# A change to a kernel

A Trainium2 kernel in raw Bass. Each change is traced through the code before it is run; then its result is given, and at the end why.

## The inputs

From the reference program:

~~~python
kernel_name = 'mk_recurrent_d2_jaxref_r4_4bec4d'
~~~

The reference program's inputs, by name, type and shape:

~~~text
L0_attn_out: float32 [4, 1024, 256]
L0_attn_W_write: float32 [256, 256]
L0_attn_W_read: float32 [256, 256]
L0_attn_W_alpha: float32 [2, 256]
L0_attn_W_beta: float32 [2, 256]
L0_attn_A_log: float32 [2]
L0_attn_dt_bias: float32 [2]
L0_ffn_Wr1: float32 [256, 64]
L0_ffn_br1: float32 [64]
L0_ffn_Wr2: float32 [64, 8]
L0_ffn_br2: float32 [8]
L0_ffn_Ws1: float32 [256, 1024]
L0_ffn_bs1: float32 [1024]
L0_ffn_Ws2: float32 [1024, 256]
L0_ffn_bs2: float32 [256]
L0_ffn_We1: float32 [8, 256, 1024]
L0_ffn_be1: float32 [8, 1024]
L0_ffn_We2: float32 [8, 1024, 256]
L0_ffn_be2: float32 [8, 256]
L1_attn_in_proj_w: float32 [1024, 256]
L1_attn_conv_w: float32 [512, 1, 4]
L1_attn_conv_b: float32 [512]
L1_attn_x_proj_w: float32 [48, 512]
L1_attn_dt_proj_w: float32 [512, 16]
L1_attn_dt_proj_b: float32 [512]
L1_attn_A_log: float32 [512, 16]
L1_attn_D_skip: float32 [512]
L1_attn_out_proj_w: float32 [256, 512]
L1_ffn_w1_w: float32 [1024, 256]
L1_ffn_w1_s: float32 [1024]
L1_ffn_w2_w: float32 [1024, 256]
L1_ffn_w2_s: float32 [1024]
L1_ffn_h1_w: float32 [1024, 1024]
L1_ffn_h1_s: float32 [1024]
L1_ffn_h2_w: float32 [1024, 1024]
L1_ffn_h2_s: float32 [1024]
L1_ffn_w3_w: float32 [256, 1024]
L1_ffn_w3_s: float32 [256]
~~~

## The kernel

This version passes the check below. Parts that the changes do not touch are left out, as marked.

~~~python
from contextlib import ExitStack
import concourse.bass as bass
from concourse import mybir
F32 = mybir.dt.float32
U32 = mybir.dt.uint32
I32 = mybir.dt.int32
FR = mybir.dt.float32r
ALU = mybir.AluOpType
ACT = mybir.ActivationFunctionType
AX = mybir.AxisListType
P = 128
B, T, D = 4, 1024, 256
NT = B * T // P
NB = B * T // 512
NSEQ = T // P
# ... lines 16 to 23 stand in the diff
def program(nc, x, wwT, wrT, wab, alog0, dtb0, wr1, br1, wr2, br2, w1a, b1a, w2a, b2a,
            inT, convw, convb, xpT, dpT, dpb, alog1, dsk, opT,
            fch, f1s, f2s, g1s, g2s, f3s, out):
    with ExitStack() as ctx:
        sem = lambda n: ctx.enter_context(nc.semaphore(n))
        pb = [ctx.enter_context(nc.psum_tensor(f"pb{i}", [P, 512], F32)) for i in range(8)]
        base = (nc.sbuf_base + 31) // 32 * 32
        at = [base]
        def sbt(name, shape, dt=F32):
            n = 4
            for k in shape[1:]:
                n *= k
            t = nc.alloc_sbuf_tensor_at(name, shape, dt, offset=at[0])
            at[0] = (at[0] + n + 31) // 32 * 32
            assert at[0] <= nc.sbuf_usable_end, (name, at[0])
            return t
        ident = sbt("ident", [P, P])
        flag = sbt("flag", [1, 8], I32)
        low_end = at[0]
        utri = sbt("utri", [P, P])
        ones = sbt("ones", [P, P])
# ... lines 45 to 47 left out
        eid = sbt("eid", [1, 24], I32)
        zt = sbt("zt", [P, D])
        bot = at[0]
        XNT = sbt("XNT", [P, 2, NT * P])
# ... lines 52 to 62 left out
        def meet(e, k):
            e.drain().then_inc(s_stage, 1)
            e.wait_ge(s_stage, 5 * k)
        wv = sbt("wv", [P, 2, D])
        wr = sbt("wr", [P, 2, D])
        wb = sbt("wb", [P, 2, 4])
# ... lines 69 to 75 left out
        S = sbt("S", [P, 2, B, P])
# ... lines 77 to 90 left out
        a_pe = Count(sem("a_pe"), ["mk", "gate", "cum"])
        a_dve = Count(sem("a_dve"), ["zt", "mk", "rnmax", "rn", "e1", "beta", "nbeta", "l0", "l1", "soft", "g0", "g1", "cum", "tl", "bec"])
        a_act = Count(sem("a_act"), ["rn", "e", "ab", "abe", "abl", "al", "ec", "ced", "tail"])
        g_pe = [Count(sem(f"g_pe{h}"), ["rkT", "z", "kk", "MT", "kq", "rkdT", "wkT", "v", *levels, "nW", "vn", "o", "S"]) for h in range(2)]
        g_dve = [Count(sem(f"g_dve{h}"), ["rk", "zz", "mx", "mn", "M", "iT", "D0", "D", "wkd", "wkt", "vs", *levels, "vn", "S"]) for h in range(2)]
# ... lines 96 to 104 left out
        def gfree(name, n, h):
# ... lines 106 to 108 left out
            n0, was = k // len(uses), uses[k % len(uses)]
# ... lines 110 to 119 left out
        def sp_a(e):
# ... lines 121 to 124 left out
            e.dma_start(wb[:], wab.rearrange("(k p) e -> p k e", p=P)).then_inc(s_wa, 16)
# ... lines 126 to 132 left out
            for u in range(NU):
                e.dma_start(xg[u * 512:(u + 1) * 512, :].rearrange("(a p) d -> p a d", p=P),
                            zt[:].rearrange("p (a m) -> p a m", a=1).to_broadcast([P, 4, D])).then_inc(s_xgz, 16)
# ... lines 136 to 151 left out
        def pool_a(e):
# ... lines 153 to 158 left out
            for l in range(7):
                w = 1 << l
                nq = P // (2 * w)
                m_ = mask[:, l, :].rearrange("p (q a) -> p q a", a=2 * w)
# ... lines 163 to 333 left out
                    e.tensor_tensor(S[:, h, :, :], four(gbank("S", n, h)), S[:, h, :, :], ALU.add).then_inc(g_dve[h].sem, 1)
# ... lines 335 to 408 left out
        def pe_a(e):
# ... lines 410 to 431 left out
            for n in range(NSEQ):
# ... lines 433 to 486 left out
                for l in range(1, 7):
                    for h in range(2):
                        W, bk = TB[h], gbank(f"P{l}", n, h)
                        if l == 1:
                            e.wait_ge(*g_act[h].at("MT", n))
                            e.wait_ge(*g_dve[h].at("D", n))
                        else:
                            e.wait_ge(*g_dve[h].at(f"D{l - 1}", n))
# ... lines 495 to 498 left out
                    for h in range(2):
# ... lines 500 to 503 left out
                        if l < 6:
                            bk = gbank(f"D{l}", n, h)
                            e.wait_ge(*gfree(f"D{l}", n, h))
# ... lines 507 to 545 left out
                for b2 in range(2):
                    bk = gbank("y", n, b2)
                    e.wait_ge(*gfree("y", n, b2))
# ... lines 549 to 554 left out
            e.wait_ge(s_tot, 1)
            e.wait_ge(s_res, 4 * NSEQ)
            e.matmul(pb[0][0:1, 0:1], tot[:], ones[:, 0:1], start=True, stop=True).then_inc(s_totp, 1)
        at[0] = bot + 32768
        ACC = sbt("ACC", [P, NT, D])
        xh0 = at[0]
# ... lines 561 to 578 stand in the diff
        idx = sbt("idx", [P, NT, 8], U32)
        idf = sbt("idf", [P, NT, 8])
        io = sbt("io", [P, 8])
        ej = sbt("ej", [P, 24])
        eji = sbt("eji", [P, 24], U32)
        jf = sbt("jf", [P, 24])
# ... lines 585 to 599 stand in the diff
        WB.append([sbt("W1h1", [P, 2, 1024], FR), sbt("W1l1", [P, 2, 1024], FR), sbt("W2h1", [P, 8, D], FR), sbt("W2l1", [P, 8, D], FR)])
# ... lines 601 to 614 stand in the diff
        GA = [(sbt(f"ya{i}", [P, D]), sbt(f"yb{i}", [P, D])) for i in range(7)]
        at[0] = bot
        xr = [(sbt(f"xr{i}", [P, 4, D]), sbt(f"sr{i}", [P, 4, D])) for i in range(2)]
        xo = [sbt(f"xo{i}", [P, 4, D]) for i in range(2)]
        assert at[0] <= bot + 32768
        at[0] = moe0
        xt = [sbt(f"xt{i}", [P, 2, 512]) for i in range(2)]
        s_wr, s_rows, s_xr, s_yo, s_x2 = sem("s_wr"), [sem(f"s_rows{i}") for i in range(3)], [sem(f"s_xr{i}") for i in range(2)], [sem(f"s_yo{i}") for i in range(2)], sem("s_x2")
        s_w1, s_w2, s_bu, s_tm = sem("s_w1"), sem("s_w2"), [sem(f"s_bu{i}") for i in range(2)], [sem(f"s_tm{i}") for i in range(2)]
# ... lines 624 to 644 stand in the diff
        def wbank(*key):
            return pb[wuse[key] % 4]
# ... lines 647 to 658 stand in the diff
        def sp_b(e):
# ... lines 660 to 729 stand in the diff
            e.tensor_tensor(gt[:], lg, r2b[:].rearrange("p (a f) -> p a f", a=1).to_broadcast([P, NT, 8]), ALU.add).then_inc(R, 1)
            e.wait_ge(*r_dve.at("gt"))
# ... lines 732 to 809 stand in the diff
                e.dma_start(rows[q % 3][:], xrow[:, 2 * q:2 * q + 2, :]).then_inc(s_rows[q % 3], 16)
            rsx = nc.sync.alloc_register("expert")
            for g in range(NU):
                if g == 0:
                    e.wait_ge(s_h, 8 * (NB - 1))
                    for i in range(3):
                        e.wait_ge(s_sct[i], 64 * len(range(i, 16, 3)))
                if g < 2:
                    e.dma_start(TM[g][:], xg[g * 512:(g + 1) * 512, :].rearrange("(a p) d -> p a d", p=P)).then_inc(s_tm[g], 16)
# ... lines 819 to 824 stand in the diff
                e.dma_start(rview[1], w2a[v].rearrange("a (k p) e -> p (a k) e", p=P)).then_inc(s_w2, 16)
                e.dma_start(BU[g % 2][:], b1a[:, v, :].rearrange("p a i -> p (a i)")).then_inc(s_bu[g % 2], 16)
                if g >= 1 and g + 1 < NU:
# ... lines 828 to 841 stand in the diff
                    for s_ in (sl1, sl2):
                        e.indirect_dma_start(xg[:, :], off(s_, 2 * q + j), rows[q % 3][:, j, :], None).then_inc(s_sct[q % 3], 16)
        def act_units(e):
            for q in range(len(steps)):
                u, it = steps[q]
                g = u - NB
                bias = b1s[:, 0, it:it + 1] if g < 0 else BU[g % 2][:, it:it + 1]
                e.wait_ge(s_h, q + 1)
                if q >= 2:
                    e.wait_ge(s_hl, q - 1)
                if g >= 0 and it == 0:
                    e.wait_ge(s_bu[g % 2], 16 * (g // 2 + 1))
                e.activation(HF[q % 2][:], wbank("h", q)[:], ACT.Silu, bias=bias).then_inc(s_hf, 1)
                if q >= 4:
                    e.wait_ge(s_ob, q - 3)
                e.wait_ge(s_hf, q + 1)
                e.activation(HH[q % 4][0][:], HF[q % 2][:], ACT.Copy).then_inc(s_hh, 1)
                if it in (5, 6) and 0 <= g + 1 < NU:
                    c = it - 5
                    e.wait_ge(s_trn, 2 * (g + 1) + c + 1)
                    if g >= 1:
                        e.wait_ge(s_h, 8 * (u - 1) + 8)
# ... lines 864 to 885 stand in the diff
                if q >= 4:
                    e.wait_ge(s_ob, q - 3)
                e.tensor_tensor(HH[q % 4][1][:], HF[q % 2][:], HH[q % 4][0][:].bitcast(F32), ALU.subtract).then_inc(s_hl, 1)
# ... lines 889 to 899 stand in the diff
                        e.tensor_tensor(l_[:], rview[m], h_[:].bitcast(F32), ALU.subtract).then_inc(s_split, 1)
                if 0 <= g1 < NU and it in (5, 6):
# ... lines 902 to 921 stand in the diff
                            e.wait_ge(s_split, 2)
                    else:
                        xh_, xl_ = [XTH[g % 2][:, k, :] for k in range(2)], [XTL[g % 2][:, k, :] for k in range(2)]
                        if it == 0:
                            e.wait_ge(s_split, 4 * (g + 1) + 2)
                            e.wait_ge(s_xtl, 2 * g + 2)
                    bk = wbank("h", q)
                    e.wait_ge(*wfree("h", q))
# ... lines 930 to 936 left out
                    if it in (5, 6) and 0 <= g + 1 < NU:
# ... lines 938 to 940 left out
                        e.wait_ge(*wfree("t", g + 1, c))
                        for j in range(4):
                            t = e.transpose(bk[:, j * P:(j + 1) * P], TM[(g + 1) % 2][:, j, c * P:(c + 1) * P], ident[:])
                        t.then_inc(s_trn, 1)
                if q >= LAG:
                    q0 = q - LAG
                    u, it = steps[q0]
                    ob = obank(u)
# ... lines 949 to 956 stand in the diff
                        for j in range(2):
                            c_ = slice((2 * b2 + j) * P, (2 * b2 + j + 1) * P)
                            for m, (ht, wt_) in enumerate(((hh, W2h), (hl, W2h), (hh, W2l))):
# ... lines 960 to 965 stand in the diff
                e.dma_start(xr[q][1][:], sd[:, 4 * q:4 * q + 4, :]).then_inc(s_xr[q], 16)
            for q in range(8):
                sl = slice(4 * q, 4 * q + 4)
                e.wait_ge(f_x2, q + 1)
                if q < 6:
                    e.dma_start(xr[q % 2][0][:], xv[:, 4 * q + 8:4 * q + 12, :]).then_inc(s_xr[q % 2], 16)
                    e.dma_start(xr[q % 2][1][:], sd[:, 4 * q + 8:4 * q + 12, :]).then_inc(s_xr[q % 2], 16)
                e.dma_start(x2d[:, sl, :], ACC[:, sl, :]).then_inc(s_x2, 16)
                if q >= 1:
                    e.wait_ge(f_xt, 2 * q)
                    e.dma_start(xnd[q - 1], xt[(q - 1) % 2][:]).then_inc(s_xnd[(q - 1) % 2], 16)
            e.wait_ge(f_xt, 16)
            e.dma_start(xnd[7], xt[1][:]).then_inc(s_xnd[1], 16)
            e.wait_ge(s_x2, 16 * 8)
            e.wait_ge(s_xnd[0], 64)
            e.wait_ge(s_xnd[1], 64)
        def pool_close(e):
            for n in range(NT):
                i = n % 7
                if n >= 7:
                    e.wait_ge(f_add, 2 * (n - 6))
                e.indirect_dma_start(GA[i][0][:], None, yg[:, :], off(sl1, n)).then_inc(s_ga[i], 16)
                e.indirect_dma_start(GA[i][1][:], None, yg[:, :], off(sl2, n)).then_inc(s_ga[i], 16)
        def dve_close(e):
            def add_up(q):
                sl = slice(4 * q, 4 * q + 4)
                for n in range(4 * q, 4 * q + 4):
                    e.wait_ge(s_ga[n % 7], 32 * (n // 7 + 1))
                    e.scalar_tensor_tensor(out=ACC[:, n, :], in0=GA[n % 7][0][:], scalar=p1[:, n:n + 1], in1=ACC[:, n, :],
                                           op0=ALU.mult, op1=ALU.add).then_inc(f_add, 1)
                    e.wait_ge(f_add, 2 * n + 1)
                    e.scalar_tensor_tensor(out=ACC[:, n, :], in0=GA[n % 7][1][:], scalar=p2[:, n:n + 1], in1=ACC[:, n, :],
                                           op0=ALU.mult, op1=ALU.add).then_inc(f_add, 1)
                e.wait_ge(f_silu, q + 1)
                e.wait_ge(s_xr[q % 2], 32 * (q // 2 + 1))
                e.tensor_tensor(ACC[:, sl, :], ACC[:, sl, :], xr[q % 2][1][:], ALU.mult).then_inc(f_mul, 1)
                e.wait_ge(f_mul, q + 1)
                e.tensor_tensor(ACC[:, sl, :], ACC[:, sl, :], xr[q % 2][0][:], ALU.add).then_inc(f_x2, 1)
                e.wait_ge(f_x2, q + 1)
                for j in range(4):
                    e.bn_stats(bnst[:, (4 * q + j) % 8, :], ACC[:, 4 * q + j, :]).then_inc(f_bn, 1)
# ... lines 1007 to 1010 left out
                e.tensor_scalar(rstd[:, sl], mv[:, sl, 1], 1e-5, None, ALU.add).then_inc(f_var, 1)
            add_up(0)
            for q in range(8):
# ... lines 1014 to 1016 left out
                e.reciprocal(rstd[:, 4 * q:4 * q + 4], rstd[:, 4 * q:4 * q + 4]).then_inc(f_rec, 1)
# ... lines 1018 to 1020 left out
                for j in range(4):
                    n = 4 * q + j
                    e.tensor_scalar(xo[q % 2][:, j, :], ACC[:, n, :], mv[:, n, 0:1], rstd[:, n:n + 1], ALU.subtract, ALU.mult).then_inc(f_nrm, 1)
        def act_close(e):
            def silu(q):
                sl = slice(4 * q, 4 * q + 4)
                e.wait_ge(f_add, 8 * q + 8)
                e.activation(ACC[:, sl, :], ACC[:, sl, :], ACT.Silu).then_inc(f_silu, 1)
                e.wait_ge(f_var, q + 1)
                e.activation(rstd[:, sl], rstd[:, sl], ACT.Sqrt).then_inc(f_std, 1)
            silu(0)
            for q in range(8):
                if q < 7:
                    silu(q + 1)
                for c in range(2):
                    e.wait_ge(f_tp, 2 * q + c + 1)
                    if q >= 2:
                        e.wait_ge(s_xnd[q % 2], 16 * (q // 2))
                    e.activation(xt[q % 2][:, c, :], pb[(2 * q + c) % 8][:], ACT.Copy).then_inc(f_xt, 1)
        def pe_close(e):
            for q in range(8):
                e.wait_ge(f_nrm, 4 * q + 4)
                for c in range(2):
                    k = 2 * q + c
                    if k >= 8:
                        e.wait_ge(f_xt, k - 7)
                    for j in range(4):
                        t = e.transpose(pb[k % 8][:, j * P:(j + 1) * P], xo[q % 2][:, j, c * P:(c + 1) * P], ident[:])
                    t.then_inc(f_tp, 1)
        HS, HF_, HH_, HO, FSHIFT = 4.0, 4.2, 6.6, 7.6, 4.0
        at[0] = low_end
# ... lines 1052 to 1180 left out
        for kind, blk, i in order:
# ... lines 1182 to 1215 left out
        def tfree(*key):
            if tuse[key] < 3:
                return s_wf, 80
            was, blk, i = tkeys[tuse[key] - 3]
# ... lines 1220 to 1238 left out
        def sp_c(e):
# ... lines 1240 to 1255 left out
            def high(n):
                if n + 4 < NB * NCH:
                    e.wait_ge(*chunk_done(n))
                    e.dma_start(WH[n % 4][:].bitcast(F32), fhd[(n + 4) % NCH]).then_inc(s_wh[n % 4], 16)
# ... lines 1260 to 1341 left out
        def dve_c(e):
# ... lines 1343 to 1350 left out
            for kind, blk, i in order:
                if kind == "cv":
                    x_ = xc[i % 2]
# ... lines 1354 to 1377 left out
                elif kind == "u":
# ... lines 1379 to 1382 left out
                    for c in range(2):
                        h_ = abank(n, c)
# ... lines 1385 to 1426 left out
        def act_c(e):
# ... lines 1428 to 1430 left out
            for kind, blk, i in order:
                if kind == "in":
                    x_ = xc[i % 2]
# ... lines 1434 to 1513 left out
                elif kind == "fin":
                    for b2 in range(2):
                        g2 = GG[:, 2 * b2:2 * b2 + 2, :]
                        e.wait_ge(*f_dve.at(f"sc{b2}", blk))
                        e.activation(g2, g2, ACT.Silu).then_inc(f_act.sem, 1)
        def pe_c(e):
# ... lines 1520 to 1537 left out
            for kind, blk, i in order:
# ... lines 1539 to 1569 left out
                elif kind == "op":
                    e.wait_ge(*p_yg.at(1, blk))
                    for b2 in range(2):
                        bk = wk("op", blk, b2)
                        e.wait_ge(*wkfree("op", blk, b2))
# ... lines 1575 to 1637 left out
                            if part == 1:
                                t.then_inc(s_lr, 1)
                    t.then_inc(f_pe.sem, 1)
        block = ctx.enter_context(nc.Block())
        @block.sync
        def _(e):
# ... lines 1644 to 1698 stand in the diff
    f1 = "L1_ffn_"
    t = lambda w: I[f1 + w].T.reshape(-1, 128, I[f1 + w].shape[0] // 128, 128).transpose(0, 2, 1, 3)
    w1, w2, h1, h2, w3 = (t(w) for w in ("w1_w", "w2_w", "h1_w", "h2_w", "w3_w"))
    out = []
    for q in range(4):
        out.append([w[k, 2 * q + j] for j in range(2) for w in (w1, w2) for k in range(2)])
# ... lines 1705 to 1710 left out
def kernel(**inputs):
# ... lines 1712 to 1714 left out
    I = {k: np.asarray(v) for k, v in inputs.items()}
    c = np.ascontiguousarray
    pk = lambda a, k: c(a.reshape(k, 128).T)
    a0, f0, a1, f1 = "L0_attn_", "L0_ffn_", "L1_attn_", "L1_ffn_"
    arr = {
# ... lines 1720 to 1722 left out
        "wab": c(np.concatenate([I[a0 + "W_beta"], I[a0 + "W_alpha"]], 0).T),
        "alog0": c(I[a0 + "A_log"]),
        "dtb0": c(I[a0 + "dt_bias"]),
        "wr1": c(I[f0 + "Wr1"]),
        "br1": c(I[f0 + "br1"].reshape(64, 1)),
        "wr2": c(I[f0 + "Wr2"]),
        "br2": c(I[f0 + "br2"]),
# ... lines 1730 to 1736 stand in the diff
        "xpT": c(I[a1 + "x_proj_w"].T),
        "dpT": c(I[a1 + "dt_proj_w"].T),
        "dpb": pk(I[a1 + "dt_proj_b"], 4),
        "alog1": c(I[a1 + "A_log"].reshape(4, 128, 16).transpose(1, 0, 2)),
        "dsk": pk(I[a1 + "D_skip"], 4),
        "opT": c(I[a1 + "out_proj_w"].T),
        "fch": ffn_chunks(I, c),
# ... lines 1744 to 1752 left out
~~~

## The check

Each version is built for the chip and then run in the instruction-level simulator with its race detector on. The run must end, and the outputs must be finite and agree with the reference within bounds. A version can fail by a data race, a semaphore race, a deadlock, NaN or inf, wrong values, a read of memory that it has not written, or a refusal by the build. The simulator fills memory that was never written with NaN and refuses most reads of bytes that still belong to an earlier tile. The race detector takes semaphore waits and drains, with what follows from them, as order. Queue order serves between TensorE's matmuls and transposes, except in the row-tile case below; on another engine it does not order a compute instruction's write after an earlier compute instruction's read, whatever the distance. It also counts as data races, when nothing orders them, two engines on one PSUM bank and 32-partition quadrant, reads included; two matmuls from different row tiles of one tiling mode into one bank and quadrant; and two Pool instructions in which different Q7 cores both read or both write the same 16 partitions, the cores being counted from each operand's start partition. A wait on an engine's compute instruction covers its earlier compute instructions. Most reads of SBUF or PSUM bytes last written under another tensor's name are refused, padding included.

## Change 1, to the kernel above

~~~diff
--- before.py
+++ after.py
@@ -16,8 +16,8 @@
 NCH = 22
 NU = 23
 class Count:
-    def __init__(self, sem, steps):
-        self.sem, self.place, self.n = sem, {s: i + 1 for i, s in enumerate(steps)}, len(steps)
+    def __init__(self, sem, steps, base=0):
+        self.sem, self.place, self.n = sem, {s: base + i + 1 for i, s in enumerate(steps)}, len(steps)
         assert len(self.place) == self.n
     def at(self, name, rnd=0):
         return self.sem, rnd * self.n + self.place[name]
@@ -561,18 +561,13 @@
         XH = sbt("XH", [P, 2, NT * P], FR)
         XL = sbt("XL", [P, 2, NT * P], FR)
         b1s = sbt("b1s", [P, 9, 8])
-        ww = sbt("ww", [P, NT, 9])
+        b2sh = sbt("b2sh", [P, 1, D])
         p1 = sbt("p1", [P, NT])
         p2 = sbt("p2", [P, NT])
         sl1 = sbt("sl1", [P, NT], U32)
         sl2 = sbt("sl2", [P, NT], U32)
         moe0 = at[0]
-        r1 = sbt("r1", [P, 2, 64])
-        r1b = sbt("r1b", [64, 1])
-        r2 = sbt("r2", [64, 8])
-        r2b = sbt("r2b", [P, 8])
-        b2s = sbt("b2s", [9, D])
-        hr = [sbt(f"hr{i}", [64, 512]) for i in range(2)]
+        at[0] = bot
         gt = sbt("gt", [P, NT, 8])
         mx = sbt("mx", [P, NT])
         top8 = sbt("top8", [P, NT, 8])
@@ -585,15 +580,14 @@
         m1 = sbt("m1", [P, NT, 8])
         m2 = sbt("m2", [P, NT, 8])
         ms = sbt("ms", [P, NT, 8])
-        pos = sbt("pos", [P, NT, 8])
-        rtot = sbt("rtot", [P, NT, 8])
+        cnts = sbt("cnts", [P, 2, NT, 8])
+        pos, rtot = cnts[:, 0], cnts[:, 1]
         cin = sbt("cin", [P, NT, 8])
         uc = sbt("uc", [P, 8])
         ui = sbt("ui", [P, 8])
         sf = sbt("sf", [P, NT])
         ioi = sbt("ioi", [P, 8], U32)
-        w2w = sbt("w2w", [P, NT, 8])
-        wT = sbt("wT", [9, NT, P])
+        assert at[0] <= bot + 32768
         at[0] = bot
         WB = [[sbt("W1h0", [P, 2, 1024], FR), sbt("W1l0", [P, 2, 1024], FR), sbt("W2h0", [P, 8, D], FR), sbt("W2l0", [P, 8, D], FR)]]
         at[0] = moe0
@@ -601,14 +595,24 @@
         raw = [sbt(f"raw{i}", [P, 2048]) for i in range(2)]
         HF = [sbt(f"HF{i}", [P, 512]) for i in range(2)]
         HH = [(sbt(f"HH{i}", [P, 512], FR), sbt(f"HL{i}", [P, 512], FR)) for i in range(4)]
+        moe1 = at[0]
+        at[0] -= 4 * 4096
+        r1 = sbt("r1", [P, 2, 64])
+        r1b = sbt("r1b", [64, 1])
+        r2 = sbt("r2", [64, 8])
+        r2b = sbt("r2b", [P, 8])
+        hr = [sbt(f"hr{i}", [64, 512]) for i in range(2)]
+        assert at[0] <= moe1
+        at[0] = moe1
         rows = [sbt(f"rows{i}", [P, 2, D]) for i in range(3)]
-        XTH, XTL, TM, BU = [], [], [], []
+        XTH, XTL, TM, BU, B2U = [], [], [], [], []
         for i in range(2):
             at[0] = xh0 + i * 16384
             XTH.append(sbt(f"XTH{i}", [P, 2, 512], FR))
             XTL.append(sbt(f"XTL{i}", [P, 2, 512], FR))
             TM.append(sbt(f"TM{i}", [P, 4, D]))
             BU.append(sbt(f"BU{i}", [P, 8]))
+            B2U.append(sbt(f"B2U{i}", [P, 1, D]))
         at[0] = xh0 + 32768
         YO = [sbt(f"YO{i}", [P, 4, D]) for i in range(2)]
         at[0] = xh0 + 32768 + 16384
@@ -624,21 +628,24 @@
         s_sct, s_ga, s_xnd = [sem(f"s_sct{i}") for i in range(3)], [sem(f"s_ga{i}") for i in range(7)], [sem(f"s_xnd{i}") for i in range(2)]
         s_xh, s_xl, s_iota, s_r1, s_relu, s_r2 = (sem(n) for n in ("s_xh", "s_xl", "s_iota", "s_r1", "s_relu", "s_r2"))
         r_dve = Count(sem("r_dve"), ["io", "gt", "mx", "sub", "sum", "rec", "gate", *[f"top{n}" for n in range(NT)], *[f"ix{n}" for n in range(NT)],
-                                     "idf", "pd", "p1a", "p1", "p2", "wa", "wb", "m1", "m2", "ms", "rtot", *[f"scan{x}" for x in range(8)],
+                                     "idf", "pd", "m1", "m2", "ms", "p1a", "p1", "p2", "cnts", *[f"scan{x}" for x in range(8)],
                                      *[f"uc{x}" for x in range(8)], "ui", "jf", "ej0", *[f"ej{x}" for x in range(1, 8)], "eid", "ub",
-                                     "pos0", "pos1", "pos2", "pos", "f1m", "f1", "sl1", "f2m", "f2", "sl2", "wa1", "wb1", "wab", "ww"])
+                                     "pos0", "pos1", "pos2", "pos", "f1m", "f1", "sl1", "f2m", "f2", "sl2"])
         r_act = Count(sem("r_act"), ["exp", "p2"])
-        s_cnt8, s_wTp, s_wT, s_b2p, s_b2 = (sem(n) for n in ("s_cnt8", "s_wTp", "s_wT", "s_b2p", "s_b2"))
+        s_cnt8, s_b2u = sem("s_cnt8"), [sem(f"s_b2u{i}") for i in range(2)]
         s_h, s_hf, s_hh, s_hl, s_ob = (sem(n) for n in ("s_h", "s_hf", "s_hh", "s_hl", "s_ob"))
-        s_split, s_trn, s_xth, s_xtl, s_acc, s_yoc = (sem(n) for n in ("s_split", "s_trn", "s_xth", "s_xtl", "s_acc", "s_yoc"))
+        s_split, s_trn, s_xth, s_xtl, s_yoc = (sem(n) for n in ("s_split", "s_trn", "s_xth", "s_xtl", "s_yoc"))
         f_bn, f_var, f_std, f_rec, f_nrm = (sem(n) for n in ("f_bn", "f_var", "f_std", "f_rec", "f_nrm"))
         f_add, f_silu, f_mul, f_x2, f_tp, f_xt = (sem(n) for n in ("f_add", "f_silu", "f_mul", "f_x2", "f_tp", "f_xt"))
         units = [(-1, blk) for blk in range(NB)] + [(g, 0) for g in range(NU)]
         steps = [(u, it) for u in range(len(units)) for it in range(8)]
         LAG = 2
+        CNT = 12
         wuse = {}
         for q, (u, it) in enumerate(steps):
             wuse["h", q] = len(wuse)
+            if q == CNT:
+                wuse["c",] = len(wuse)
             if it in (5, 6) and 0 <= u + 1 - NB < NU:
                 wuse["t", u + 1 - NB, it - 5] = len(wuse)
         wkeys = list(wuse)
@@ -647,12 +654,14 @@
         def wfree(*key):
             was = wkeys[wuse[key] - 4] if wuse[key] >= 4 else None
             if was is None:
-                return s_b2, NT // 2
+                return s_relu, NB
+            if was[0] == "c":
+                return r_dve.at("cnts")
             return (s_hf, was[1] + 1) if was[0] == "h" else (s_xtl, 2 * was[1] + was[2] + 1)
         def obank(u):
             return pb[4:6] if u % 2 == 0 else pb[6:8]
         def wslot(u):
-            return 0 if u < NB else (u - NB + 1) % 2
+            return 1 if u < NB else (u - NB) % 2
         bcn = lambda ap, f=8: ap[:].rearrange("p (n a) -> p n a", a=1).to_broadcast([P, NT, f])
         rview = [raw[m][:].rearrange("p (k e) -> p k e", k=(2, 8)[m]) for m in range(2)]
         off = lambda t_, n: bass.IndirectOffsetOnAxis(ap=t_[:, n:n + 1], axis=0)
@@ -660,70 +669,60 @@
             e.dma_start(r1[:], wr1.rearrange("(k p) e -> p k e", p=P)).then_inc(s_wr, 16)
             e.dma_start(r1b[:], br1).then_inc(s_wr, 16)
             e.dma_start(r2[:], wr2).then_inc(s_wr, 16)
+            e.dma_start(rview[0], w1a[0].rearrange("(k p) e -> p k e", p=P)).then_inc(s_w1, 16)
+            e.dma_start(rview[1], w2a[0].rearrange("(k p) e -> p k e", p=P)).then_inc(s_w2, 16)
             e.dma_start(r2b[:], br2.partition_broadcast(P)).then_inc(s_wr, 16)
-            e.dma_start(b2s[:], b2a).then_inc(s_wr, 16)
             e.dma_start(b1s[:], b1a).then_inc(s_wr, 16)
+            e.dma_start(b2sh[:], b2a[:, 0:1, :]).then_inc(s_wr, 16)
         def pool_b(e):
             e.iota(ioi[:], pattern=[[1, 8]], base=0, channel_multiplier=0).then_inc(s_iota, 1)
             e.iota(eji[:], pattern=[[1, 24]], base=0, channel_multiplier=0).then_inc(s_iota, 1)
         def act_b(e):
-            for q in range(NB):
+            def high(q):
                 sl = slice(q * 512, (q + 1) * 512)
                 e.activation(XH[:, :, sl], XNT[:, :, sl], ACT.Copy).then_inc(s_xh, 1)
+            high(0)
+            high(1)
             e.wait_ge(s_wr, 96)
             for blk in range(NB):
                 e.wait_ge(s_r1, blk + 1)
                 if blk >= 2:
                     e.wait_ge(s_r2, blk - 1)
-                e.activation(hr[blk % 2][:], pb[blk % 6][0:64, :], ACT.Relu, bias=r1b[:, 0:1]).then_inc(s_relu, 1)
+                e.activation(hr[blk % 2][:], pb[blk % 4][0:64, :], ACT.Relu, bias=r1b[:, 0:1]).then_inc(s_relu, 1)
+                if blk + 2 < NB:
+                    high(blk + 2)
             e.wait_ge(*r_dve.at("sub"))
             e.activation(gt[:], gt[:], ACT.Exp).then_inc(r_act.sem, 1)
-            e.wait_ge(*r_dve.at("pd"))
-            e.activation(p2[:], p2[:], ACT.Exp, scale=0.5).then_inc(r_act.sem, 1)
-            for q in range(8):
-                e.wait_ge(s_wTp, q + 1)
-                e.activation(wT[:, 4 * q:4 * q + 4, :], pb[q % 6][0:9, :].rearrange("p (a m) -> p a m", a=4), ACT.Copy).then_inc(s_wT, 1)
-            for q in range(NT // 2):
-                e.wait_ge(s_b2p, q + 1)
-                e.activation(ACC[:, 2 * q:2 * q + 2, :], pb[q % 8][:].rearrange("p (a m) -> p a m", a=2), ACT.Copy).then_inc(s_b2, 1)
         def pe_b(e):
+            def hidden(blk):
+                if blk >= 4:
+                    e.wait_ge(s_relu, blk - 3)
+                for k in range(2):
+                    t = e.matmul(pb[blk % 4][0:64, :], r1[:, k, :], XNT[:, k, blk * 512:(blk + 1) * 512], start=(k == 0), stop=(k == 1))
+                t.then_inc(s_r1, 1)
             e.wait_ge(s_wr, 96)
+            hidden(0)
             for blk in range(NB):
-                if blk >= 6:
-                    e.wait_ge(s_relu, blk - 5)
-                for k in range(2):
-                    t = e.matmul(pb[blk % 6][0:64, :], r1[:, k, :], XNT[:, k, blk * 512:(blk + 1) * 512], start=(k == 0), stop=(k == 1))
-                t.then_inc(s_r1, 1)
+                if blk + 1 < NB:
+                    hidden(blk + 1)
                 e.wait_ge(s_relu, blk + 1)
                 for n in range(blk * 4, blk * 4 + 4):
                     t = e.matmul(pb[6][:, n * 8:n * 8 + 8], hr[blk % 2][:, (n % 4) * P:(n % 4 + 1) * P], r2[:], start=True, stop=True)
                 t.then_inc(s_r2, 1)
-            e.wait_ge(*r_dve.at("ms"))
-            mv_ = ms[:].rearrange("p n f -> p (n f)")
-            e.matmul(pb[7][:, 0:256], utri[:], mv_, start=True, stop=True)
-            e.matmul(pb[7][:, 256:512], ones[:], mv_, start=True, stop=True).then_inc(s_cnt8, 1)
-            e.wait_ge(*r_dve.at("ww"))
-            for q in range(8):
-                if q >= 6:
-                    e.wait_ge(s_wT, q - 5)
-                for j in range(4):
-                    t = e.transpose(pb[q % 6][0:9, j * P:(j + 1) * P], ww[:, 4 * q + j, :], ident[:])
-                t.then_inc(s_wTp, 1)
-            e.wait_ge(s_wT, 8)
-            for q in range(NT // 2):
-                if q >= 8:
-                    e.wait_ge(s_b2, q - 7)
-                for j in range(2):
-                    t = e.matmul(pb[q % 8][:, j * D:(j + 1) * D], wT[:, 2 * q + j, :], b2s[:], start=True, stop=True)
-                t.then_inc(s_b2p, 1)
         def dve_b(e):
-            R = r_dve.sem
             e.wait_ge(s_iota, 1)
-            e.tensor_copy(io[:], ioi[:]).then_inc(R, 1)
+            e.tensor_copy(io[:], ioi[:]).then_inc(r_dve.sem, 1)
             for q in range(NB):
                 sl = slice(q * 512, (q + 1) * 512)
                 e.wait_ge(s_xh, q + 1)
                 e.tensor_tensor(XL[:, :, sl], XNT[:, :, sl], XH[:, :, sl].bitcast(F32), ALU.subtract).then_inc(s_xl, 1)
+                if q in (3, 6):
+                    m = q // 6
+                    e.wait_ge((s_w1, s_w2)[m], 16)
+                    e.tensor_copy(WB[1][2 * m][:], rview[m]).then_inc(s_split, 1)
+                    e.wait_ge(s_split, 2 * m + 1)
+                    e.tensor_tensor(WB[1][2 * m + 1][:], rview[m], WB[1][2 * m][:].bitcast(F32), ALU.subtract).then_inc(s_split, 1)
+            R = r_dve.sem
             lg = pb[6][:, 0:256].rearrange("p (n f) -> p n f", f=8)
             e.wait_ge(s_wr, 96)
             e.wait_ge(s_r2, NB)
@@ -732,78 +731,83 @@
             e.tensor_reduce(mx[:], gt[:], AX.X, ALU.max).then_inc(R, 1)
             e.wait_ge(*r_dve.at("mx"))
             e.tensor_tensor(gt[:], gt[:], bcn(mx), ALU.subtract).then_inc(R, 1)
-            e.wait_ge(*r_act.at("exp"))
-            e.tensor_reduce(mx[:], gt[:], AX.X, ALU.add).then_inc(R, 1)
-            e.wait_ge(*r_dve.at("sum"))
-            e.reciprocal(mx[:], mx[:]).then_inc(R, 1)
-            e.wait_ge(*r_dve.at("rec"))
-            e.tensor_tensor(gt[:], gt[:], bcn(mx), ALU.mult).then_inc(R, 1)
-            e.wait_ge(*r_dve.at("gate"))
-            for n in range(NT):
-                e.max(top8[:, n, :], gt[:, n, :]).then_inc(R, 1)
-            e.wait_ge(*r_dve.at(f"top{NT - 1}"))
-            for n in range(NT):
-                e.max_index(idx[:, n, :], top8[:, n, :], gt[:, n, :]).then_inc(R, 1)
-            e.wait_ge(*r_dve.at(f"ix{NT - 1}"))
-            e.tensor_copy(idf[:], idx[:]).then_inc(R, 1)
-            e.tensor_tensor(p2[:], top8[:, :, 1], top8[:, :, 0], ALU.subtract).then_inc(R, 1)
-            e.wait_ge(*r_act.at("p2"))
-            e.tensor_scalar(p1[:], p2[:], 1.0, None, ALU.add).then_inc(R, 1)
-            e.wait_ge(*r_dve.at("p1a"))
-            e.reciprocal(p1[:], p1[:]).then_inc(R, 1)
-            e.wait_ge(*r_dve.at("p1"))
-            e.tensor_tensor(p2[:], p2[:], p1[:], ALU.mult).then_inc(R, 1)
+        def route(e, q):
+            R = r_dve.sem
             iob = io[:].rearrange("p (a f) -> p a f", a=1).to_broadcast([P, NT, 8])
-            e.tensor_tensor(ww[:, :, 1:9], idf[:, :, 0:1].to_broadcast([P, NT, 8]), iob, ALU.is_equal).then_inc(R, 1)
-            e.tensor_tensor(w2w[:], idf[:, :, 1:2].to_broadcast([P, NT, 8]), iob, ALU.is_equal).then_inc(R, 1)
-            e.tensor_tensor(m1[:], idf[:, :, 0:1].to_broadcast([P, NT, 8]), iob, ALU.is_equal).then_inc(R, 1)
-            e.tensor_tensor(m2[:], idf[:, :, 1:2].to_broadcast([P, NT, 8]), iob, ALU.is_equal).then_inc(R, 1)
-            e.wait_ge(*r_dve.at("m2"))
-            e.tensor_tensor(ms[:], m1[:], m2[:], ALU.add).then_inc(R, 1)
-            e.wait_ge(s_cnt8, 1)
-            e.tensor_copy(rtot[:], pb[7][:, 256:512].rearrange("p (n f) -> p n f", f=8)).then_inc(R, 1)
-            e.wait_ge(*r_dve.at("rtot"))
-            for x_ in range(8):
-                e.tensor_tensor_scan(cin[:, :, x_], ones[:, 0:NT], rtot[:, :, x_], 0.0, ALU.mult, ALU.add).then_inc(R, 1)
-            e.wait_ge(*r_dve.at("scan7"))
-            e.tensor_scalar(uc[:], cin[:, NT - 1, :], 0.0, None, ALU.is_gt).then_inc(R, 1)
-            for x_ in range(1, 8):
-                e.wait_ge(*r_dve.at(f"uc{x_ - 1}"))
-                e.scalar_tensor_tensor(out=uc[:], in0=cin[:, NT - 1, :], scalar=512.0 * x_, in1=uc[:], op0=ALU.is_gt, op1=ALU.add).then_inc(R, 1)
-            e.wait_ge(*r_dve.at("uc7"))
-            e.tensor_tensor_scan(ui[:], ones[:, 0:8], uc[:], 0.0, ALU.mult, ALU.add).then_inc(R, 1)
-            e.wait_ge(s_iota, 2)
-            e.tensor_copy(jf[:], eji[:]).then_inc(R, 1)
-            e.memset(ej[:], 1.0).then_inc(R, 1)
-            for x_ in range(7):
-                e.wait_ge(*r_dve.at(f"ej{x_}"))
-                e.scalar_tensor_tensor(out=ej[:], in0=jf[:], scalar=ui[:, x_:x_ + 1], in1=ej[:], op0=ALU.is_ge, op1=ALU.add).then_inc(R, 1)
-            e.wait_ge(*r_dve.at("ej7"))
-            e.tensor_copy(eid[:], ej[0:1, :]).then_inc(R, 1)
-            e.tensor_tensor(uc[:], ui[:], uc[:], ALU.subtract).then_inc(R, 1)
-            e.tensor_tensor(pos[:], pb[7][:, 0:256].rearrange("p (n f) -> p n f", f=8), ms[:], ALU.subtract).then_inc(R, 1)
-            e.wait_ge(*r_dve.at("pos0"))
-            e.tensor_tensor(pos[:], pos[:], cin[:], ALU.add).then_inc(R, 1)
-            e.wait_ge(*r_dve.at("pos1"))
-            e.tensor_tensor(pos[:], pos[:], rtot[:], ALU.subtract).then_inc(R, 1)
-            e.wait_ge(*r_dve.at("pos2"))
-            e.scalar_tensor_tensor(out=pos[:], in0=uc[:].rearrange("p (a f) -> p a f", a=1).to_broadcast([P, NT, 8]),
-                                   scalar=512.0, in1=pos[:], op0=ALU.mult, op1=ALU.add).then_inc(R, 1)
-            e.wait_ge(*r_dve.at("pos"))
-            for m_, s_, k in ((m1, sl1, "f1"), (m2, sl2, "f2")):
+            if q == 0:
+                e.wait_ge(*r_act.at("exp"))
+                e.tensor_reduce(mx[:], gt[:], AX.X, ALU.add).then_inc(R, 1)
+                e.wait_ge(*r_dve.at("sum"))
+                e.reciprocal(mx[:], mx[:]).then_inc(R, 1)
+                e.wait_ge(*r_dve.at("rec"))
+                e.tensor_tensor(gt[:], gt[:], bcn(mx), ALU.mult).then_inc(R, 1)
+                e.wait_ge(*r_dve.at("gate"))
+            if q < 4:
+                for n in range(8 * q, 8 * q + 8):
+                    e.max(top8[:, n, :], gt[:, n, :]).then_inc(R, 1)
+            elif q < 8:
+                e.wait_ge(*r_dve.at(f"top{NT - 1}"))
+                for n in range(8 * q - 32, 8 * q - 24):
+                    e.max_index(idx[:, n, :], top8[:, n, :], gt[:, n, :]).then_inc(R, 1)
+            elif q == 8:
+                e.wait_ge(*r_dve.at(f"ix{NT - 1}"))
+                e.tensor_copy(idf[:], idx[:]).then_inc(R, 1)
+                e.tensor_tensor(p2[:], top8[:, :, 1], top8[:, :, 0], ALU.subtract).then_inc(R, 1)
+                e.wait_ge(*r_dve.at("idf"))
+                e.tensor_tensor(m1[:], idf[:, :, 0:1].to_broadcast([P, NT, 8]), iob, ALU.is_equal).then_inc(R, 1)
+                e.tensor_tensor(m2[:], idf[:, :, 1:2].to_broadcast([P, NT, 8]), iob, ALU.is_equal).then_inc(R, 1)
+                e.wait_ge(*r_dve.at("m2"))
+                e.tensor_tensor(ms[:], m1[:], m2[:], ALU.add).then_inc(R, 1)
+            elif q == 11:
+                e.wait_ge(*r_act.at("p2"))
+                e.tensor_scalar(p1[:], p2[:], 1.0, None, ALU.add).then_inc(R, 1)
+                e.wait_ge(*r_dve.at("p1a"))
+                e.reciprocal(p1[:], p1[:]).then_inc(R, 1)
+                e.wait_ge(*r_dve.at("p1"))
+                e.tensor_tensor(p2[:], p2[:], p1[:], ALU.mult).then_inc(R, 1)
+            elif q == 13:
+                e.wait_ge(s_cnt8, 1)
+                e.tensor_copy(cnts[:], wbank("c")[:].rearrange("p (a n f) -> p a n f", a=2, f=8)).then_inc(R, 1)
+                e.wait_ge(*r_dve.at("cnts"))
+                for x_ in range(8):
+                    e.tensor_tensor_scan(cin[:, :, x_], ones[:, 0:NT], rtot[:, :, x_], 0.0, ALU.mult, ALU.add).then_inc(R, 1)
+            elif q == 14:
+                e.wait_ge(*r_dve.at("scan7"))
+                e.tensor_scalar(uc[:], cin[:, NT - 1, :], 0.0, None, ALU.is_gt).then_inc(R, 1)
+                for x_ in range(1, 8):
+                    e.wait_ge(*r_dve.at(f"uc{x_ - 1}"))
+                    e.scalar_tensor_tensor(out=uc[:], in0=cin[:, NT - 1, :], scalar=512.0 * x_, in1=uc[:], op0=ALU.is_gt, op1=ALU.add).then_inc(R, 1)
+                e.wait_ge(*r_dve.at("uc7"))
+                e.tensor_tensor_scan(ui[:], ones[:, 0:8], uc[:], 0.0, ALU.mult, ALU.add).then_inc(R, 1)
+            elif q == 15:
+                e.wait_ge(s_iota, 2)
+                e.tensor_copy(jf[:], eji[:]).then_inc(R, 1)
+                e.memset(ej[:], 1.0).then_inc(R, 1)
+                e.wait_ge(*r_dve.at("jf"))
+                for x_ in range(7):
+                    e.wait_ge(*r_dve.at(f"ej{x_}"))
+                    e.scalar_tensor_tensor(out=ej[:], in0=jf[:], scalar=ui[:, x_:x_ + 1], in1=ej[:], op0=ALU.is_ge, op1=ALU.add).then_inc(R, 1)
+            elif q == 16:
+                e.wait_ge(*r_dve.at("ej7"))
+                e.tensor_copy(eid[:], ej[0:1, :]).then_inc(R, 1)
+                e.tensor_tensor(uc[:], ui[:], uc[:], ALU.subtract).then_inc(R, 1)
+                e.tensor_tensor(pos[:], pos[:], ms[:], ALU.subtract).then_inc(R, 1)
+                e.wait_ge(*r_dve.at("pos0"))
+                e.tensor_tensor(pos[:], pos[:], cin[:], ALU.add).then_inc(R, 1)
+                e.wait_ge(*r_dve.at("pos1"))
+                e.tensor_tensor(pos[:], pos[:], rtot[:], ALU.subtract).then_inc(R, 1)
+                e.wait_ge(*r_dve.at("pos2"))
+                e.scalar_tensor_tensor(out=pos[:], in0=uc[:].rearrange("p (a f) -> p a f", a=1).to_broadcast([P, NT, 8]),
+                                       scalar=512.0, in1=pos[:], op0=ALU.mult, op1=ALU.add).then_inc(R, 1)
+            elif q in (17, 18):
+                m_, s_, k = ((m1, sl1, "f1"), (m2, sl2, "f2"))[q - 17]
+                e.wait_ge(*r_dve.at("pos"))
                 e.tensor_tensor(m_[:], m_[:], pos[:], ALU.mult).then_inc(R, 1)
                 e.wait_ge(*r_dve.at(k + "m"))
                 e.tensor_reduce(sf[:], m_[:], AX.X, ALU.add).then_inc(R, 1)
                 e.wait_ge(*r_dve.at(k))
                 e.tensor_copy(s_[:], sf[:]).then_inc(R, 1)
-            e.tensor_tensor(ww[:, :, 1:9], ww[:, :, 1:9], bcn(p1), ALU.mult).then_inc(R, 1)
-            e.tensor_tensor(w2w[:], w2w[:], bcn(p2), ALU.mult).then_inc(R, 1)
-            e.wait_ge(*r_dve.at("wb1"))
-            e.tensor_tensor(ww[:, :, 1:9], ww[:, :, 1:9], w2w[:], ALU.add).then_inc(R, 1)
-            e.memset(ww[:, :, 0:1], 1.0).then_inc(R, 1)
         def sp_units(e):
-            e.dma_start(rview[0], w1a[0].rearrange("(k p) e -> p k e", p=P)).then_inc(s_w1, 16)
-            e.dma_start(rview[1], w2a[0].rearrange("(k p) e -> p k e", p=P)).then_inc(s_w2, 16)
             for q in range(16):
                 if q >= 3:
                     e.wait_ge(s_sct[q % 3], 64 * (q // 3))
@@ -819,6 +823,8 @@
                 e.wait_ge(s_split, 4 * g + 4)
                 if g >= 2:
                     e.wait_ge(s_hf, 8 * (NB + g - 1))
+                if g == 0:
+                    e.wait_ge(*r_dve.at("eid"))
                 e.reg_load(rsx, eid[0:1, g:g + 1])
                 v = bass.ds(e.snap(rsx, min_val=1, max_val=8), 1)
                 e.dma_start(rview[0], w1a[v].rearrange("a (k p) e -> p (a k) e", p=P)).then_inc(s_w1, 16)
@@ -828,14 +834,17 @@
                     e.wait_ge(s_trn, 2 * g)
                     e.dma_start(TM[(g + 1) % 2][:], xg[(g + 1) * 512:(g + 2) * 512, :].rearrange("(a p) d -> p a d", p=P)).then_inc(s_tm[(g + 1) % 2], 16)
                 if g >= 2:
-                    e.wait_ge(s_yoc, 2 * g - 2)
+                    e.wait_ge(s_yoc, 2 * (NB + g - 1))
+                e.dma_start(B2U[g % 2][:], b2a[:, v, :]).then_inc(s_b2u[g % 2], 16)
+                if g >= 2:
                     e.dma_start(yg[(g - 2) * 512:(g - 1) * 512, :].rearrange("(a p) d -> p a d", p=P), YO[g % 2][:]).then_inc(s_yo[g % 2], 16)
             for g in (NU - 2, NU - 1):
-                e.wait_ge(s_yoc, 2 * g + 2)
+                e.wait_ge(s_yoc, 2 * (NB + g + 1))
                 e.dma_start(yg[g * 512:(g + 1) * 512, :].rearrange("(a p) d -> p a d", p=P), YO[g % 2][:]).then_inc(s_yo[g % 2], 16)
             e.wait_ge(s_yo[0], 16 * len(range(0, NU, 2)))
             e.wait_ge(s_yo[1], 16 * len(range(1, NU, 2)))
         def pool_units(e):
+            e.wait_ge(*r_dve.at("sl2"))
             for q in range(16):
                 e.wait_ge(s_rows[q % 3], 16 * (q // 3 + 1))
                 for j in range(2):
@@ -864,22 +873,21 @@
                     elif g == -1:
                         e.wait_ge(s_h, 8 * (NB - 1))
                     e.activation(XTH[(g + 1) % 2][:, c, :], wbank("t", g + 1, c)[:], ACT.Copy).then_inc(s_xth, 1)
-                if q >= LAG and steps[q - LAG][1] == 7 and steps[q - LAG][0] >= NB:
-                    yo_out(e, steps[q - LAG][0])
-            yo_out(e, len(units) - 1)
-        def yo_out(e, u):
-            g = u - NB
-            e.wait_ge(s_ob, 8 * (u + 1))
-            if g >= 2:
-                e.wait_ge(s_yo[g % 2], 16 * (g // 2))
-            for b2 in range(2):
-                e.activation(YO[g % 2][:, 2 * b2:2 * b2 + 2, :], obank(u)[b2][:].rearrange("p (a m) -> p a m", a=2), ACT.Copy).then_inc(s_yoc, 1)
+                if q == 9:
+                    e.wait_ge(*r_dve.at("pd"))
+                    e.activation(p2[:], p2[:], ACT.Exp, scale=0.5).then_inc(r_act.sem, 1)
         def dve_units(e):
-            for m in range(2):
-                e.wait_ge((s_w1, s_w2)[m], 16)
-                e.tensor_copy(WB[0][2 * m][:], rview[m]).then_inc(s_split, 1)
-                e.wait_ge(s_split, 2 * m + 1)
-                e.tensor_tensor(WB[0][2 * m + 1][:], rview[m], WB[0][2 * m][:].bitcast(F32), ALU.subtract).then_inc(s_split, 1)
+            def out(u):
+                g = u - NB
+                e.wait_ge(s_ob, 8 * (u + 1))
+                if g >= 0:
+                    e.wait_ge(s_b2u[g % 2], 16 * (g // 2 + 1))
+                if g >= 2:
+                    e.wait_ge(s_yo[g % 2], 16 * (g // 2))
+                for b2 in range(2):
+                    to = ACC[:, u * 4 + 2 * b2:u * 4 + 2 * b2 + 2, :] if g < 0 else YO[g % 2][:, 2 * b2:2 * b2 + 2, :]
+                    bias = (b2sh if g < 0 else B2U[g % 2])[:].to_broadcast([P, 2, D])
+                    e.tensor_tensor(to, obank(u)[b2][:].rearrange("p (a m) -> p a m", a=2), bias, ALU.add).then_inc(s_yoc, 1)
             for q in range(len(steps)):
                 u, it = steps[q]
                 e.wait_ge(s_hh, q + 1)
@@ -889,11 +897,13 @@
                 g1 = u + 1 - NB
                 if 0 <= g1 < NU and it in (2, 3, 4, 5):
                     m, half = (it - 2) // 2, it % 2
-                    h_, l_ = WB[(g1 + 1) % 2][2 * m], WB[(g1 + 1) % 2][2 * m + 1]
+                    h_, l_ = WB[g1 % 2][2 * m], WB[g1 % 2][2 * m + 1]
                     if half == 0:
                         e.wait_ge((s_w1, s_w2)[m], 16 * (g1 + 2))
                         if g1 >= 1:
                             e.wait_ge(s_ob, 8 * (NB + g1 - 1))
+                        else:
+                            e.wait_ge(*r_dve.at("sl2"))
                         e.tensor_copy(h_[:], rview[m]).then_inc(s_split, 1)
                     else:
                         e.wait_ge(s_split, 4 * (g1 + 1) + 2 * m + 1)
@@ -902,20 +912,18 @@
                     c = it - 5
                     e.wait_ge(s_xth, 2 * g1 + c + 1)
                     e.tensor_tensor(XTL[g1 % 2][:, c, :], wbank("t", g1, c)[:], XTH[g1 % 2][:, c, :].bitcast(F32), ALU.subtract).then_inc(s_xtl, 1)
-                if q >= LAG and steps[q - LAG][1] == 7 and steps[q - LAG][0] < NB:
-                    u0 = steps[q - LAG][0]
-                    e.wait_ge(s_ob, 8 * (u0 + 1))
-                    for b2 in range(2):
-                        n = u0 * 4 + 2 * b2
-                        e.tensor_tensor(ACC[:, n:n + 2, :], obank(u0)[b2][:].rearrange("p (a m) -> p a m", a=2), ACC[:, n:n + 2, :], ALU.add).then_inc(s_acc, 1)
+                if q >= LAG and steps[q - LAG][1] == 7:
+                    out(steps[q - LAG][0])
+                route(e, q)
+            out(len(units) - 1)
         def pe_units(e):
-            e.wait_ge(s_b2, NT // 2)
             for q in range(len(steps) + LAG):
                 if q < len(steps):
                     u, it = steps[q]
                     g = u - NB
                     W1h, W1l = WB[wslot(u)][0:2]
                     if g < 0:
+                        e.wait_ge(s_xl, u + 1)
                         sl = slice(u * 512, (u + 1) * 512)
                         xh_, xl_ = [XH[:, k, sl] for k in range(2)], [XL[:, k, sl] for k in range(2)]
                         if q == 0:
@@ -949,8 +957,10 @@
                     W2h, W2l = WB[wslot(u)][2:4]
                     hh, hl = HH[q0 % 4]
                     if it == 0:
+                        if u == 1:
+                            e.wait_ge(*r_dve.at("gt"))
                         if u >= 2:
-                            e.wait_ge(*((s_acc, 2 * (u - 1)) if u - 2 < NB else (s_yoc, 2 * (u - 1 - NB))))
+                            e.wait_ge(s_yoc, 2 * (u - 1))
                         e.wait_ge(s_split, 4 if u < NB else 4 * (u - NB + 1) + 4)
                     e.wait_ge(s_hl, q0 + 1)
                     for b2 in range(2):
@@ -960,6 +970,12 @@
                                 t = e.matmul(ob[b2][:, j * D:(j + 1) * D], ht[:, c_], wt_[:, it, :],
                                              start=(it == 0 and j == 0 and m == 0), stop=(it == 7 and m == 2), skip_group_check=True)
                     t.then_inc(s_ob, 1)
+                if q == CNT:
+                    mv_, bk = ms[:].rearrange("p n f -> p (n f)"), wbank("c")
+                    e.wait_ge(*r_dve.at("ms"))
+                    e.wait_ge(*wfree("c"))
+                    e.matmul(bk[:, 0:256], utri[:], mv_, start=True, stop=True)
+                    e.matmul(bk[:, 256:512], ones[:], mv_, start=True, stop=True).then_inc(s_cnt8, 1)
         def sp_close(e):
             for q in range(2):
                 e.dma_start(xr[q][0][:], xv[:, 4 * q:4 * q + 4, :]).then_inc(s_xr[q], 16)
@@ -1644,55 +1660,50 @@
             sp_a(e)
             meet(e, 1)
             sp_b(e)
+            sp_units(e)
             meet(e, 2)
-            sp_units(e)
+            sp_close(e)
             meet(e, 3)
-            sp_close(e)
-            meet(e, 4)
             sp_c(e)
         @block.tensor
         def _(e):
             pe_a(e)
             meet(e, 1)
             pe_b(e)
+            pe_units(e)
             meet(e, 2)
-            pe_units(e)
+            pe_close(e)
             meet(e, 3)
-            pe_close(e)
-            meet(e, 4)
             pe_c(e)
         @block.vector
         def _(e):
             dve_a(e)
             meet(e, 1)
             dve_b(e)
+            dve_units(e)
             meet(e, 2)
-            dve_units(e)
+            dve_close(e)
             meet(e, 3)
-            dve_close(e)
-            meet(e, 4)
             dve_c(e)
         @block.scalar
         def _(e):
             act_a(e)
             meet(e, 1)
             act_b(e)
+            act_units(e)
             meet(e, 2)
-            act_units(e)
+            act_close(e)
             meet(e, 3)
-            act_close(e)
-            meet(e, 4)
             act_c(e)
         @block.gpsimd
         def _(e):
             pool_a(e)
             meet(e, 1)
             pool_b(e)
+            pool_units(e)
             meet(e, 2)
-            pool_units(e)
+            pool_close(e)
             meet(e, 3)
-            pool_close(e)
-            meet(e, 4)
             pool_c(e)
 def ffn_chunks(I, c):
     import numpy as np
@@ -1730,7 +1741,7 @@
         "w1a": c(np.concatenate([I[f0 + "Ws1"][None], I[f0 + "We1"]], 0)),
         "b1a": c(np.concatenate([I[f0 + "bs1"][None], I[f0 + "be1"]], 0).reshape(9, 8, 128).transpose(2, 0, 1)),
         "w2a": c(np.concatenate([I[f0 + "Ws2"][None], I[f0 + "We2"]], 0)),
-        "b2a": c(np.concatenate([I[f0 + "bs2"][None], I[f0 + "be2"]], 0)),
+        "b2a": c(np.broadcast_to(np.concatenate([I[f0 + "bs2"][None], I[f0 + "be2"]], 0), (128, 9, 256))),
         "inT": c(I[a1 + "in_proj_w"].T),
         "convw": c(I[a1 + "conv_w"].reshape(4, 128, 4).transpose(1, 0, 2)),
         "convb": pk(I[a1 + "conv_b"], 4),
~~~

### Trace

1. Hunks in order.
   - `Count` gains `base=0`, which is unused in the lines printed.
   - `ww`, `b2s`, `w2w` and `wT` go, and `b2sh` arrives. The routing tiles `gt` … `ioi` move from `moe0` to `at[0] = bot`, and `pos` and `rtot` become views of `cnts`.
   - `r1`, `r1b`, `r2`, `r2b`, `hr` move over the `HH` area, and `B2U` is added.
   - `r_dve` is re-listed. `s_b2u` is added, `s_acc` and the bias semaphores go, and a key `"c"` enters `wuse`.
   - `wfree` and `wslot` change.
   - `sp_b`, `act_b`, `pe_b` and `dve_b` are interleaved. The tail of routing becomes `route(e, q)` inside `dve_units`.
   - The output copy moves from ACT to `out(u)` on DVE. PE gains the count matmuls at q == 12.
   - The meet between phase b and the units goes. `b2a` is broadcast on the host.

2. `s_wr`: the DMAs are r1, r1b, r2, r2b, b1s, b2sh. Six times 16 is 96, matching `wait_ge(s_wr, 96)`. `b2a` is now (128, 9, 256), and `b2a[:, 0:1, :]` fits `b2sh` [P, 1, 256].

3. `pe_b` banks: `hidden(blk)` writes `pb[blk % 4]`. For blk 4 it waits `s_relu` 1, which frees bank 0. For blk 7 it waits 4, which frees bank 3. The logits use pb6. In the units, keys h0 to h3 wait `s_relu` 8, so banks 0 to 3 are drained. `obank(1)` is pb6 and pb7, and u == 1 waits `r_dve.at("gt")`, after which DVE has read the logits. These close.

4. Key "c": h0 … h12 take 0 … 12, since units with it 5, 6 carry "t" keys only from u = 7. So "c" is 13, bank 1. Its predecessor is index 9, h9, with wait `s_hf` 10. At q == 12 PE also waits `ms`, which DVE makes in `route(8)`; that needs `s_hh` 9, hence h8, already issued. The key four later is h16 (index 17), and it waits `cnts`, made in `route(13)`, reachable from h13. No cycle.

5. Overlay on `HH`: `at[0] -= 4 * 4096` puts `r1` at the start of HH0. `act_units` writes HH0 only after `act_b` waited for "sub", which follows the DVE read of `r2b` in "gt". PE's last read of `hr` precedes `s_r2` 8, which DVE waited before "gt". Closed.

6. `yo` counts: `out(u)` gives two `s_yoc` per unit. For g = 2, SP waits 2 * (8 + 1) = 18, which is units 0 to 8, so g = 0 is out. The last wait is 2 * (8 + 22 + 1) = 62, all units. B2U slot 0 is rewritten at g = 2 after the same 18, so its reader is done.

7. WB: the shared unit is in slot 1. For g1 = 0 the slot is 0, at `bot`, and DVE waits `sl2` before `e.tensor_copy(h_[:], rview[m])`. At that point of unit 7, q is 58, long after `route(18)`. The routing tiles at `bot` are done; `eid`, still read, lies outside. Closed for the late end of their life.

8. The early end of that life: who else owns the bytes at `bot`? `XNT = sbt("XNT", [P, 2, NT * P])` stands directly after `bot = at[0]` and takes 2 * 4096 * 4 = 32768 bytes. The moved tiles begin at the same `bot`. Offsets: gt 0, mx 1024, top8 1152, idx 2176, idf 3200, io 4224, ej 4256, eji 4352, jf 4448, m1 4544, m2 5568, ms 6592, cnts 7616, cin 9664, uc 10688, ui 10720, sf 10752, ioi 10880 to 10912.

9. Is XNT still live when they are first written? In phase b, ACT reads `XNT[:, :, sl]` in `high(q)`, PE reads `XNT[:, k, blk * 512:...]` in `hidden`, and DVE reads it for `XL`. For `gt` the writer waits `s_r2` 8, so every PE hidden read is over. ACT's copies are covered by `s_xh` 8. DVE's XL 0 to 6 are covered by the wait on `s_split` 3, and XL 7 reads byte 14336 up in k = 0, beyond 10912. So `gt` and its followers close.

10. Not so the three index tiles. Pool, right after meet 1, runs `e.iota(ioi[:], ...)` and `e.iota(eji[:], ...)` with no wait. `eji` at 4352 to 4448 is XNT k = 0 columns 1088 to 1111, inside block 2. `ioi` at 10880 is columns 2720 to 2727, inside block 5. DVE's first instruction copies to `io`, columns 1056 to 1063, also block 2.

11. Readers of those columns: `hidden(2)` on PE waits only `s_wr` and `s_relu`, and reads columns 1024 to 1535. `high(2)` on ACT waits `s_r1`. Neither waits `s_iota`, and Pool waits nobody. The only meet lies before both. Could an indirect chain order them? ACT's and PE's inputs come from SP's DMAs and from each other; before these reads neither waits for anything in `dve_b`. So the Pool write to `eji` and PE's and ACT's reads of XNT are unordered on every schedule. DVE's own `s_iota` wait of 1 covers `ioi` only, and `eji` is the second iota, so XL 2 is also unordered with it.

12. The same access has a second face. By the time `high(2)` runs, the bytes were last written as `eji` and `io`, so XNT's read finds another tensor's bytes and the values would be spoiled. In the old layout these tiles sat above `moe0`, clear of XNT. The new assert `at[0] <= bot + 32768` checks size only.

13. Weighing: the banks, counts and slot handovers close. The index tiles under a live XNT do not. The conflict is met at the first reading of block 2. It is unordered in every schedule, between Pool and PE or ACT, and between DVE's `io` write and PE. The stale-name read is met at the same instruction and is the near alternative. A data race is the more likely first report.

Verdict before the run: it fails with a data race (chance of passing: 4 in 100).

### Result

The version failed with a data race.

~~~text
RaceCondition: Single-core race (core 0)
READ(XNT_58) without proper synchronization with prior op WRITE(eji_141) which is Pool instruction #145, but this READ is only synchronized with Pool instructions through #143.
Prior Instruction I-33488 :  PL Iota out=[dt.uint32@eji_141_set:[[24, 128], [1, 24]]] pattern=[[1, 24]] base=0 channel_multiplier=0  update:S[s_iota]++1
Current Instruction I-28250 : ACT Activation out=[dt.float32r@XH_126_set+1024:[[8192, 128], [4096, 2], [1, 512]]] in=[dt.float32@XNT_58_set+1024:[[8192, 128], [4096, 2], [1, 512]], 0, 1, 0] func=ActivationFunctionType.Copy  update:S[s_xh]++1
~~~

## Trying a fix

Steps 10 and 11 already found it: Pool instruction #145, the iota into `eji_141` under `XNT` block 2, against ACT's `high(2)`, whose read at +1024 is ordered with Pool only through #143. `io` and `ioi` carry the same slip, so all three need bytes outside `XNT`.

~~~diff
--- before.py
+++ after.py
@@ -567,4 +567,6 @@
         sl1 = sbt("sl1", [P, NT], U32)
         sl2 = sbt("sl2", [P, NT], U32)
+        io = sbt("io", [P, 8])
+        eji = sbt("eji", [P, 24], U32)
         moe0 = at[0]
         at[0] = bot
@@ -574,7 +576,5 @@
         idx = sbt("idx", [P, NT, 8], U32)
         idf = sbt("idf", [P, NT, 8])
-        io = sbt("io", [P, 8])
         ej = sbt("ej", [P, 24])
-        eji = sbt("eji", [P, 24], U32)
         jf = sbt("jf", [P, 24])
         m1 = sbt("m1", [P, NT, 8])
@@ -587,5 +587,4 @@
         ui = sbt("ui", [P, 8])
         sf = sbt("sf", [P, NT])
-        ioi = sbt("ioi", [P, 8], U32)
         assert at[0] <= bot + 32768
         at[0] = bot
@@ -603,4 +602,5 @@
         r2b = sbt("r2b", [P, 8])
         hr = [sbt(f"hr{i}", [64, 512]) for i in range(2)]
+        ioi = sbt("ioi", [P, 8], U32)
         assert at[0] <= moe1
         at[0] = moe1
~~~

`io` and `eji` take 128 bytes below `moe0`, which `b2sh` saved against `ww`, so `moe0` returns to its passing place. They must outlive the first units. `ioi` is read once, before `sub`, and ACT waits for `sub` before it writes the `HH` tiles over it. The remaining overlays are first written after `s_r2` reaches 8. The main risk is a second fault that the early race hid in the merged phases. Chance of passing: 83 in 100.

The patched version passed the check.

The pass confirms that the patch cures the fault; no chip ran it. It gives up only the 128 bytes saved below `moe0`, and no move was tested alone. "The remaining overlays are first written after `s_r2` reaches 8" holds for the tiles left at `bot`, not for `r1` and `hr`, which are written earlier over the `HH` bytes. Another place, untested, is the tail of `ACC`, first written by `out(7)`.

## Why change 1 failed

The deciding rule comes from the code, which gives two names to one range of bytes. Before the change the routing tiles that it moved to `bot` stood after `moe0`, clear of `XNT`. The Trainium skill's architecture overview says that engines synchronize only through semaphores, so a chip could be harmed too. `dve_b` even writes `io` before its own XL subtraction for that block, which spoils the input whatever the timing. The chip result is not run.

The trace in hindsight. The forecast was right. Steps 8, 10 and 11 decided it: the overlay, the iotas without a wait, and the missing chain to PE and ACT. The result settles step 13's doubt over which report comes first: the race between Pool and ACT. Step 12's stale read was not reported; the patched version does not have it, since the three tiles no longer share XNT's bytes. The pairs with PE and with DVE's XL 2 follow from the code, but the message does not name them.

To carry over. When tiles are moved onto a buffer that is still live, compute each tile's bytes and check its first writer against every remaining reader of the old buffer. Setup writes such as an iota or a constant copy, which run with little or no wait, need this most.
